# A change to a kernel

A Trainium2 kernel in raw Bass. Each change is traced through the code before it is run; then its result is given, and at the end why.

## The inputs

From the reference program:

~~~python
kernel_name = 'mk_vit_tower_d1_tok_img768_r4_ecd18a'
~~~

The reference program's inputs, by name, type and shape:

~~~text
x: float32 [2, 32, 128, 128]
L0_tok_conv_w: float32 [128, 32, 8, 8]
L0_tok_conv_b: float32 [128]
L0_tok_ln1_g: float32 [2, 128]
L0_tok_ln1_b: float32 [2, 128]
L0_tok_qkv_w: float32 [2, 128, 1536]
L0_tok_out_w: float32 [2, 512, 128]
L0_tok_out_b: float32 [2, 128]
L0_tok_ln2_g: float32 [2, 128]
L0_tok_ln2_b: float32 [2, 128]
L0_tok_ff1_w: float32 [2, 128, 512]
L0_tok_ff1_b: float32 [2, 512]
L0_tok_ff2_w: float32 [2, 512, 128]
L0_tok_ff2_b: float32 [2, 128]
L0_tok_lnf_g: float32 [128]
L0_tok_lnf_b: float32 [128]
L0_tok_head_w: float32 [128, 192]
L0_tok_head_b: float32 [192]
L0_attn_W_qkv: float32 [192, 576]
L0_attn_W_out: float32 [192, 192]
L0_attn_b_out: float32 [192]
L0_ffn_w_fc: float32 [768, 192]
L0_ffn_b_fc: float32 [768]
L0_ffn_w_proj: float32 [192, 768]
L0_ffn_b_proj: float32 [192]
L0_ffn_alpha_e: float32 [3]
L0_ffn_alpha_r: float32 [3]
~~~

## The kernel

This version passes the check below. Parts that the changes do not touch are left out, as marked.

~~~python
from contextlib import ExitStack
import numpy as np
import concourse.bass as bass
from concourse import mybir
F32 = mybir.dt.float32
F32R = mybir.dt.float32r
U8 = mybir.dt.uint8
ALU = mybir.AluOpType
ACT = mybir.ActivationFunctionType
AX_X = mybir.AxisListType.X
P = 128
IMAGES, LAYERS = 2, 2
CHANNELS, SIDE, PATCH = 32, 128, 8
TOKENS = (SIDE // PATCH) ** 2
TILES = TOKENS // P
D = 128
# ... lines 17 to 27 left out
EPC = EP // P
H3, D3 = 12, 16
HMAX = 768
HC = HMAX // P
# ... lines 32 to 36 left out
STEPS = IMAGES * LAYERS
V_ORDER = (0, 2, 1, 3, 4, 6, 5, 7)
COL = {}
for _name, _n in (("ln1_g", LAYERS), ("ln1_b", LAYERS), ("ln2_g", LAYERS), ("ln2_b", LAYERS),
                  ("ff1_b", LAYERS * FC), ("lnf_g", 1), ("lnf_b", 1), ("b_fc", HC)):
# ... lines 42 to 44 left out
for _name, _n in (("out_b", LAYERS * D), ("ff2_b", LAYERS * D), ("head_b", E), ("b_out", E), ("b_proj", E)):
# ... lines 46 to 53 left out
FC_MIX, PROJ_MIX, BIAS_MIX = 0, EPC * HSEG, EPC * HSEG + HC * (ESEG + 1)
# ... lines 55 to 59 left out
def build(nc, small, embed0, patches1, qkv_w, rest_w, rows, mix, fc_w, proj_w, head_w, aqkv_w, aout_w, out):
    with ExitStack() as ctx:
# ... lines 62 to 80 left out
        qkvw = [sb(f"qkvw{l}", [P, 3 * INNER]) for l in range(LAYERS)]
# ... lines 82 to 86 left out
        qkvw_parts = [parts(f"qkvw{l}", [P, 3 * INNER]) for l in range(LAYERS)]
        ff1w_parts = [parts(f"ff1w{l}", [P, FF]) for l in range(LAYERS)]
        aqkvw_parts = parts("aqkvw", [P, EPC, 3 * E])
        fcw_parts = parts("fcw", [P, EPC, HMAX])
        restw = [sb(f"restw{l}", [P, PAIRS * D + FF + FC * D]) for l in range(LAYERS)]
# ... lines 92 to 94 left out
        projw_raw = sb("projw_raw", [P, HC, E])
# ... lines 96 to 104 left out
        proj_mix = coef[:, PROJ_MIX:BIAS_MIX].rearrange("p (c s) -> p c s", c=HC)
        bias_mix = coef[:, BIAS_MIX:NMIX]
        fcw = fcw_raw
        projw = projw_raw
        fcb = sb("fcb", [P, HC])
# ... lines 110 to 152 left out
        hid3 = [patches1_sb[:, HC * i:HC * (i + 1), :] for i in range(IMAGES)]
# ... lines 154 to 159 left out
        bank = [ctx.enter_context(nc.psum_tensor(f"bank{i}", [P, 512], F32)) for i in range(8)]
        KB, QB, VB = bank[0:2], bank[2:4], bank[4:6]
        SB_, CB = bank[6], bank[7]
        EMB = [KB, [SB_, CB]]
        XB, WB = [VB[0], QB[1]], [VB[1], SB_]
        FF2, FF2_LAST = KB, VB
        HB = [KB[0], SB_]
        T3, T4 = [KB[1], KB[0]], [SB_, CB]
        FB = [[SB_, CB, KB[0]], [KB[0], KB[1], SB_]]
        loaded = {n: sem(f"loaded_{n}") for n in (
            ["small", "mix", "rows", "fc", "proj", "head", "aqkv", "aout", "qkv1"]
            + [f"embed{j}" for j in range(CONV_PIECES)] + [f"second{j}" for j in range(SECOND_PIECES)]
            + [f"qkv0_{n}" for n in "qkv"] + [f"rest{l}" for l in range(LAYERS)])}
# ... lines 173 to 176 left out
        split_hi, split_lo = ({n: sem(f"{n}_{part}") for n in ("qkv0_q", "qkv0_k", "qkv0_v", "qkv1", "ff1_0", "ff1_1", "aqkv", "fc")}
                              for part in ("hi", "lo"))
        fc_mixed = sem("fc_mixed")
        mixed_weights = sem("mixed_weights")
        conv_done = sem("conv_done")
        x_ready = sems("x_ready")
        moments, rstd_ready, xn_ready, turned, tile0_ready, tile1_ready, norm_ready, yT_lo_ready = (
            sems(n) for n in ("moments", "rstd_ready", "xn_ready", "turned", "tile0_ready", "tile1_ready",
                              "norm_ready", "yT_lo_ready"))
# ... lines 186 to 198 left out
        x_mid, ff1_done, hid_ready, ff2_done, x_new = (
            sems(n) for n in ("x_mid", "ff1_done", "hid_ready", "ff2_done", "x_new"))
# ... lines 201 to 205 left out
        head_done, qk3_done, v3_done, qk3m_ready, qk3e_ready, qk3_ready, v3_ready = (
            sem(n) for n in ("head_done", "qk3_done", "v3_done", "qk3m_ready", "qk3e_ready", "qk3_ready", "v3_ready"))
# ... lines 208 to 213 left out
        def LN1(l):
            return 2 * l
        def LN2(l):
            return 2 * l + 1
        LNF, LN3, LN4 = 2 * LAYERS, 2 * LAYERS + 1, 2 * LAYERS + 2
        TURNED = {LNF: 3 * LAYERS + 1, LN3: 3 * LAYERS + 3, LN4: 3 * LAYERS + 5}
        TURNED.update({LN1(l): 3 * l + 2 for l in range(LAYERS)})
        TURNED.update({LN2(l): 3 * l + 3 for l in range(LAYERS)})
        LOW = {LN3: 2 * LAYERS + 1, LN4: 2 * LAYERS + 2}
        LOW.update({n: n + 1 for n in range(2 * LAYERS)})
        XN = {n: TILES * n for n in range(LN4 + 1)}
        HALVES = [SB_, CB]
        def hi3_count(i, n):
            return IMAGES * (n - LN3) + i + 1
# ... lines 228 to 230 left out
        def _(sp):
# ... lines 232 to 259 left out
            sp.dma_start(fcw_raw, fc_w).then_inc(loaded["fc"], 16)
# ... lines 261 to 266 left out
        def _(pe):
            PARTS = {"high": (0, 0), "weight_low": (1, 0), "low": (0, 1)}
            def ends(which, n, chunks):
                return {"start": which == "high" and n == 0, "stop": which == "low" and n == chunks - 1}
# ... lines 271 to 296 left out
            def turn_norm1(i, l, banks):
                for t in range(TILES):
                    pe.wait_ge(xn_ready[i], XN[LN1(l)] + t + 1)
                    nc.tensor.transpose(banks[t][:, t * P:(t + 1) * P], xn[i][:, t, 0:D], ident).then_inc(turned[i], 1)
            def turn_norm(i, n, dst):
                for t in range(TILES):
                    pe.wait_ge(xn_ready[i], XN[n] + t + 1)
                    mm = nc.tensor.transpose(dst[:, t * P:(t + 1) * P], xn[i][:, t, 0:D], ident)
                mm.then_inc(turned[i], 1)
            def turn_norm3(i, n, banks):
                for c in range(EPC):
                    rows = (P, REST)[c]
                    for t in range(TILES):
                        pe.wait_ge(xn_ready[i], XN[n] + t + 1)
                        mm = nc.tensor.transpose(banks[c][0:rows, t * P:(t + 1) * P], xn[i][:, t, c * P:c * P + rows], ident)
                    mm.then_inc(turned[i], 1)
# ... lines 313 to 317 left out
            def k_chunk(l, i, c):
                k_part(l, i, c, "high")
                k_part(l, i, c, "weight_low")
                return k_part(l, i, c, "low")
# ... lines 322 to 367 left out
            def ff1_part(l, i, c, which):
                dst = (SB_ if c < 2 else CB)
# ... lines 370 to 372 left out
            def ff1(l, i):
# ... lines 374 to 380 left out
                pe.wait_ge(yT_lo_ready[i], LOW[LN2(l)])
                ff1_part(l, i, 0, "low")
                ff1_part(l, i, 1, "high")
                ff1_part(l, i, 1, "weight_low")
                ff1_part(l, i, 1, "low").then_inc(ff1_done[i], 1)
                ff1_part(l, i, 2, "low")
                ff1_part(l, i, 3, "high")
                ff1_part(l, i, 3, "weight_low")
                ff1_part(l, i, 3, "low").then_inc(ff1_done[i], 1)
            def ff2(l, i, banks):
                for c, t in ((0, 0), (0, 1), (1, 1), (1, 0), (2, 0), (3, 0), (2, 1), (3, 1)):
                    pe.wait_ge(hid_ready[i], FC * l + c + 1)
                    mm = nc.tensor.matmul(banks[t][:, 0:D], hid[i][:, c, t * P:(t + 1) * P],
                                          ff2w(l, c), start=(c == 0), stop=(c == FC - 1))
                    if c == FC - 1:
                        mm.then_inc(ff2_done[i], 1)
            def head(i):
                pe.wait_ge(loaded["head"], 16)
                pe.wait_ge(norm_ready[i], 2 * LAYERS + 1)
# ... lines 400 to 411 left out
            def product3(dst, i, which, tokens, weights, at, weight_is_left):
                order = parts3(i, which)
                for k, (y, part, c) in enumerate(order):
                    pair = (y[:, tokens], weights[part][:, c, at])
                    left, right = pair[::-1] if weight_is_left else pair
                    mm = nc.tensor.matmul(dst, left, right, start=(which == "high" and k == 0),
                                          stop=(which == "low" and k == len(order) - 1))
# ... lines 419 to 421 left out
            def v3_part(i, t, which):
                return product3(VB[t][:, 0:E], i, which, slice(t * P, (t + 1) * P), aqkvw_parts, slice(2 * E, 3 * E), False)
            def wait_norm3(i, n):
                pe.wait_ge(hi3_ready[0], hi3_count(i, n))
            def wait_norm3_low(i, n):
                pe.wait_ge(yT_lo_ready[i], LOW[n])
            def qk3(i):
                pe.wait_ge(split_lo["aqkv"], EPC)
                pe.wait_ge(end_zeroed, 2)
                wait_norm3(i, LN3)
                qk3_part(i, 0, "high")
                qk3_part(i, 1, "high")
                wait_norm3_low(i, LN3)
                for t in range(TILES):
                    qk3_part(i, t, "low").then_inc(qk3_done, 1)
# ... lines 437 to 472 left out
            def fc3_part(i, hc, which):
                return product3(FB[i][hc // 2][:, (hc % 2) * TOKENS:(hc % 2 + 1) * TOKENS], i, which, slice(0, TOKENS),
                                fcw_parts, slice(hc * P, (hc + 1) * P), True)
            def fc3_chunk(i, hc):
                fc3_part(i, hc, "high")
                return fc3_part(i, hc, "low")
            def proj3(i, c, tiles=range(TILES)):
                pe.wait_ge(hid3_ready, HC * i + c + 1)
                for t in tiles:
                    mm = nc.tensor.matmul(QB[t][:, 0:E], hid3[i][:, c, t * P:(t + 1) * P],
                                          projw[:, c, :], start=(c == 0), stop=(c == HC - 1))
                    if c == HC - 1:
                        mm.then_inc(proj_done, 1)
            warm_up(CB)
# ... lines 487 to 491 left out
            for s in range(STEPS):
# ... lines 493 to 502 left out
                k_part(l, i, 2, "weight_low")
                k_part(l, i, 0, "weight_low")
                if s == 0:
                    conv(1, 7, 8)
                pe.wait_ge(yT_lo_ready[i], LOW[LN1(l)])
                k_part(l, i, 2, "low")
                k_chunk(l, i, 3).then_inc(k_done[i], 1)
                k_part(l, i, 0, "low")
                k_chunk(l, i, 1).then_inc(k_done[i], 1)
                q_part(l, i, 1, "high")
                if l == 0:
                    pe.wait_ge(split_lo["qkv0_q"], 1)
                q_part(l, i, 0, "weight_low")
                q_part(l, i, 0, "low").then_inc(q_done[i], 1)
                q_part(l, i, 1, "weight_low")
                q_part(l, i, 1, "low").then_inc(q_done[i], 1)
                if s == 0:
                    conv(1, 8, 9)
                if l == 0:
                    pe.wait_ge(split_lo["qkv0_v"], 1)
                if s:
                    pe.wait_ge(x_mid[ip], TILES * (lp + 1))
                v_part(l, i, 1, "high")
                v_part(l, i, 0, "high")
                if s:
                    turn_norm(ip, LN2(lp), SB_)
                v_part(l, i, 0, "weight_low")
                v_part(l, i, 0, "low").then_inc(v_done[i], 1)
                v_part(l, i, 1, "weight_low")
                v_part(l, i, 1, "low").then_inc(v_done[i], 1)
                turn_k(l, i)
                if s:
                    ff1(lp, ip)
                else:
                    conv(1, 9, 13)
                for t in range(TILES):
                    context(l, i, t)
                if s:
                    ff2(lp, ip, FF2)
                else:
                    conv(1, 13, KCONV)
                turn_q(l, i, 0)
                if s == 0:
                    pe.wait_ge(x_ready[1], TILES)
                context_out(l, i)
                turn_q(l, i, 1)
                attend(l, i, 0)
                if s < STEPS - 1:
                    turn_norm1(1 - i, (s + 1) // 2, HALVES)
                else:
                    turn_norm(0, LNF, CB)
                attend(l, i, 1)
# ... lines 555 to 571 stand in the diff
            turn_q3(0)
            turn_norm3(1, LN3, T3)
            attend3(0)
            qk3(1)
            v3_part(1, 0, "high")
            v3_part(1, 0, "low").then_inc(v3_done, 1)
            pe.wait_ge(h2_ready[0], 1)
            v3_part(1, 1, "high")
            turn_norm3(0, LN4, T4)
            v3_part(1, 1, "low").then_inc(v3_done, 1)
            k3_over_tokens(1)
            context3(1)
            pe.wait_ge(split_lo["fc"], EPC)
            wait_norm3(0, LN4)
            wait_norm3_low(0, LN4)
            fc3_chunk(0, 0)
            fc3_chunk(0, 2)
            context_out3(1)
            turn_q3(1)
            fc3_chunk(0, 1).then_inc(fc_done, 1)
            fc3_chunk(0, 3).then_inc(fc_done, 1)
            attend3(1)
            fc3_chunk(0, 4)
            fc3_chunk(0, 5).then_inc(fc_done, 1)
            pe.wait_ge(mixed_weights, 2)
            for c in range(4):
                proj3(0, c)
            turn_norm3(1, LN4, T4)
            for c in range(4, HC):
                proj3(0, c)
            wait_norm3(1, LN4)
            for hc in (0, 2):
                fc3_part(1, hc, "high")
            wait_norm3_low(1, LN4)
            fc3_part(1, 0, "low")
            fc3_chunk(1, 1).then_inc(fc_done, 1)
            fc3_part(1, 2, "low")
            fc3_chunk(1, 3).then_inc(fc_done, 1)
            fc3_chunk(1, 4)
            pe.wait_ge(outs_ready[0], TILES)
            proj3(1, 0)
            fc3_chunk(1, 5).then_inc(fc_done, 1)
            for c in range(1, 4):
                proj3(1, c)
            for t in range(TILES):
                for c in range(4, HC):
                    proj3(1, c, (t,))
        @block.vector
        def _(dve):
            def add_moments(i, n, src, t, width, ready, count):
                dve.wait_ge(ready, count)
                if n in (LN1(0), LN3):
# ... lines 624 to 633 left out
            def norm_apply(i, n, src, width):
                dve.wait_ge(rstd_ready[i], n + 1)
                for t in range(TILES):
                    nc.vector.tensor_scalar(xn[i][:, t, 0:width], src[:, t, 0:width], mv[i][:, t, 0:1],
                                            rstd[i][:, t:t + 1], ALU.subtract, ALU.mult).then_inc(xn_ready[i], 1)
            def normf_centre(i):
                for t in range(TILES):
                    dve.wait_ge(moments[i], 2 * TILES * LNF + TILES + t + 1)
# ... lines 642 to 648 left out
            def norm1_tile0(i, l, bankof):
                g, b = col("ln1_g", l), col("ln1_b", l)
                dve.wait_ge(turned[i], TURNED[LN1(l)] - 1)
                nc.vector.tensor_scalar(yT_hi[i][:, 0:P], bankof[:, 0:P], g, b, ALU.mult, ALU.add).then_inc(tile0_ready[i], 1)
                nc.vector.tensor_scalar(yT[i][:, 0:P], bankof[:, 0:P], g, b, ALU.mult, ALU.add).then_inc(tile0_ready[i], 1)
            def norm1_low(i, l):
                dve.wait_ge(tile0_ready[i], 2 * l + 2)
                dve.wait_ge(tile1_ready[i], 2 * l + 2)
                nc.vector.tensor_tensor(yT_lo[i][:], yT[i][:], yT_hi[i][:].bitcast(F32),
                                        ALU.subtract).then_inc(yT_lo_ready[i], 1)
            def norm2_low(i, l):
                dve.wait_ge(norm_ready[i], 2 * l + 2)
                nc.vector.tensor_tensor(yT_lo[i][:], yT[i][:], yT_hi[i][:].bitcast(F32),
                                        ALU.subtract).then_inc(yT_lo_ready[i], 1)
# ... lines 663 to 666 left out
            def norm3_low(i, n, c, bankof):
# ... lines 668 to 670 left out
                else:
                    nc.vector.tensor_tensor(yT3_end[i][REST:P, :], bankof[0:REST, 0:TOKENS],
                                            yT3_end[i][0:REST, :].bitcast(F32), ALU.subtract).then_inc(yT_lo_ready[i], 1)
# ... lines 674 to 739 left out
            def add_attention(l, i, t):
# ... lines 741 to 743 left out
                nc.vector.tensor_tensor(x[i][:, t, :], VB[t][:, 0:D], xb[i][:, t, :], ALU.add).then_inc(x_mid[i], 1)
            def add_ff(l, i, t, banks):
# ... lines 746 to 748 left out
                nc.vector.tensor_tensor(x[i][:, t, :], banks[t][:, 0:D], xb[i][:, t, :], ALU.add).then_inc(x_new[i], 1)
            def h_from_head(i, t):
                dve.wait_ge(headb_ready, 1)
                dve.wait_ge(rstd_ready[i], LNF + 1)
# ... lines 753 to 755 left out
            def phi3_min(i, t):
                dve.wait_ge(qk3_done, TILES * i + t + 1)
                nc.vector.tensor_scalar(qk3m[i][:, t, :], QB[t][:, 0:2 * E], 0.0, None,
                                        ALU.min).then_inc(qk3m_ready, 1)
            def phi3_sum(i, t):
                dve.wait_ge(qk3e_ready, TILES * i + t + 1)
                nc.vector.scalar_tensor_tensor(out=qk3[i][:, t, :], in0=QB[t][:, 0:2 * E], scalar=0.0,
                                               in1=qk3e[i][:, t, :], op0=ALU.max, op1=ALU.add).then_inc(qk3_ready, 1)
# ... lines 764 to 790 left out
            def v3_to_sbuf(i, t):
                dve.wait_ge(v3_done, TILES * i + t + 1)
# ... lines 793 to 814 left out
            for w in (aqkvw_parts[1], fcw_parts[1]):
# ... lines 816 to 819 left out
            norm_stats(0, LN1(0), x[0], D, x_ready[0], 1, 1)
            norm_apply(0, LN1(0), x[0], D)
            weight_low_part("qkv0_k", 1, qkvw[0][:, THIRDS["k"]], qkvw_parts[0][0][:, THIRDS["k"]],
                            qkvw_parts[0][1][:, THIRDS["k"]])
            norm1_tile0(0, 0, VB[0])
            norm1_low(0, 0)
            for s in range(STEPS):
                l, i = divmod(s, IMAGES)
                lp, ip = divmod(s - 1, IMAGES)
                k_max(l, i, 1)
                k_max(l, i, 0)
                if s:
                    norm_apply(ip, LN2(lp), x[ip], D)
                q_max(l, i, 0)
                q_max(l, i, 1)
                q_shift(l, i, 0)
                q_shift(l, i, 1)
                k_to_sbuf(l, i, 0)
                k_to_sbuf(l, i, 1)
                v_to_sbuf(l, i, 1)
                q_sum(l, i, 0)
                k_inverse_sum(l, i)
                q_inverse_sum(l, i, 0)
                context_part(l, i)
                q_sum(l, i, 1)
                context_blocks(l, i)
                q_inverse_sum(l, i, 1)
                if s:
                    for t in range(TILES):
                        add_ff(lp, ip, t, FF2)
                        add_moments(ip, LN1(lp + 1), x[ip], t, D, x_new[ip], TILES * lp + t + 1)
                    for t in range(TILES):
                        close_moments(ip, LN1(lp + 1), t, D, t + 1)
                else:
                    for t in range(TILES):
                        x_from_conv(1, t)
                    norm_stats(1, LN1(0), x[1], D, x_ready[1], 1, 1)
                    mix_masks()
                context_scaled(l, i, 1)
                if s < STEPS - 1:
                    norm_apply(1 - i, LN1((s + 1) // 2), x[1 - i], D)
                else:
                    normf_centre(0)
                if s == 0:
                    mix_sum()
                add_attention(l, i, 0)
                if s < STEPS - 1:
                    norm1_tile0(1 - i, (s + 1) // 2, SB_)
                    norm1_low(1 - i, (s + 1) // 2)
                add_moments(i, LN2(l), x[i], 0, D, x_mid[i], TILES * l + 1)
                add_attention(l, i, 1)
                close_moments(i, LN2(l), 0, D, 1)
# ... lines 872 to 895 stand in the diff
            q3_times_k_sum(0)
            kv3_masked(0)
            k3_denominator(0)
            k3_guard(0)
            z3_from_denominator(0)
            z3_apply(0)
            norm_apply(1, LN3, h[1], E)
            norm3_high(1, LN3, 0, T3[0])
            for c in range(EPC):
                norm3_low(1, LN3, c, T3[c])
            add_attention3(0)
            norm_stats(0, LN4, h[0], E, h2_ready[0], 1, 0)
            for t in range(TILES):
                phi3_min(1, t)
            norm_apply(0, LN4, h[0], E)
            for t in range(TILES):
                phi3_sum(1, t)
            v3_to_sbuf(1, 1)
            for c in range(EPC):
                norm3_low(0, LN4, c, T4[c])
            q3_times_k_sum(1)
            kv3_masked(1)
            k3_denominator(1)
            k3_guard(1)
            z3_from_denominator(1)
            z3_apply(1)
            q3_to_sbuf(1)
            add_attention3(1)
            norm_stats(1, LN4, h[1], E, h2_ready[1], 1, 0)
            norm_apply(1, LN4, h[1], E)
            norm3_high(1, LN4, 0, T4[0])
            for c in range(EPC):
                norm3_low(1, LN4, c, T4[c])
            add_ff3(0)
            add_ff3(1)
        @block.scalar
        def _(act):
            def load_table(func):
                nc.scalar.activation(table_in[:], minus_half[:], func).then_inc(table_loaded, 1)
            def norm1_tile1(i, l, bankof):
                g, b = col("ln1_g", l), col("ln1_b", l)
                at = slice(P, 2 * P)
                act.wait_ge(turned[i], TURNED[LN1(l)])
                nc.scalar.activation(yT_hi[i][:, at], bankof[:, at], ACT.Identity, bias=b, scale=g).then_inc(tile1_ready[i], 1)
                nc.scalar.activation(yT[i][:, at], bankof[:, at], ACT.Identity, bias=b, scale=g).then_inc(tile1_ready[i], 1)
            def norm2_high(i, l, bankof):
                act.wait_ge(turned[i], TURNED[LN2(l)])
                nc.scalar.activation(yT_hi[i][:], bankof[:, 0:TOKENS], ACT.Identity, bias=col("ln2_b", l),
                                     scale=col("ln2_g", l)).then_inc(norm_ready[i], 1)
            def norm2_full(i, l, bankof):
                act.wait_ge(turned[i], TURNED[LN2(l)])
                nc.scalar.activation(yT[i][:], bankof[:, 0:TOKENS], ACT.Identity, bias=col("ln2_b", l),
                                     scale=col("ln2_g", l)).then_inc(norm_ready[i], 1)
            def normf(i, bankof):
                act.wait_ge(turned[i], TURNED[LNF])
# ... lines 951 to 953 left out
                rows = (P, REST)[c]
                nc.scalar.activation((yT3_hi, yT3_end)[c][i][0:rows, :], bankof[0:rows, 0:TOKENS],
                                     ACT.Copy).then_inc(hi3_ready[c], 1)
            def q3_to_sbuf(i):
                act.wait_ge(qz3_turned, i + 1)
                nc.scalar.activation(qzT3[i][:].rearrange("p c t -> p (c t)"),
                                     QB[0][0:EC, 0:ECH * TOKENS], ACT.Copy).then_inc(qzT3_ready, 1)
            def weight_high_part(name, raw, hi):
                nc.scalar.activation(hi, raw, ACT.Copy).then_inc(split_hi[name], 1)
            def k_exp(l, i):
                for c in (2, 3, 0, 1):
                    act.wait_ge(nkmax_ready[i], 2 * l + 2 - c // 2)
                    nc.scalar.activation(kexp[i][:, c, :], KB[c // 2][:, (c % 2) * TOKENS:(c % 2 + 1) * TOKENS],
                                         ACT.Exp, bias=nkmax[i][:, c:c + 1],
                                         accum_out=ksum[i][:, c:c + 1]).then_inc(kexp_ready[i], 1)
            def q_exp(l, i, t):
                act.wait_ge(qsub_ready, TILES * step(l, i) + t + 1)
                nc.scalar.activation(q[i][:, t, :], q[i][:, t, :], ACT.Exp).then_inc(qexp_ready, 1)
            def v_to_sbuf(l, i, t):
                act.wait_ge(v_done[i], TILES * l + t + 1)
                nc.scalar.activation(vtok[i][:, t, :], VB[t][:], ACT.Copy, scale=DH ** -0.5).then_inc(vtok_even_ready[i], 1)
            def context_scaled(l, i, c):
                act.wait_ge(cw_done[i], l + 1)
                act.wait_ge(rksum_ready[i], l + 1)
                if c == 3:
                    act.wait_ge(cw1_ready[i], l + 1)
                nc.scalar.activation(cw[i][:, c, :], WB[c % 2][:, (c // 2) * D:(c // 2 + 1) * D], ACT.Copy,
                                     scale=rksum[i][:, c:c + 1]).then_inc(cw_ready[i], 1)
            def q_to_sbuf(l, i, t):
                act.wait_ge(q_turned[i], TILES * l + t + 1)
                nc.scalar.activation(qT[i][:, t, :], QB[t][:], ACT.Copy).then_inc(qT_ready[i], 1)
            def gelu(l, i):
                for c in range(FC):
                    act.wait_ge(ff1_done[i], 2 * l + c // 2 + 1)
                    src = (SB_ if c < 2 else CB)
                    nc.scalar.activation(hid[i][:, c, :], src[:, (c % 2) * TOKENS:(c % 2 + 1) * TOKENS], ACT.Gelu,
                                         bias=col("ff1_b", l * FC + c)).then_inc(hid_ready[i], 1)
            def phi3_exp(i, t):
                act.wait_ge(qk3m_ready, TILES * i + t + 1)
                nc.scalar.activation(qk3e[i][:, t, :], qk3m[i][:, t, :], ACT.Exp).then_inc(qk3e_ready, 1)
            def v3_to_sbuf(i, t):
                act.wait_ge(v3_done, TILES * i + t + 1)
                nc.scalar.activation(v3[i][:, t, :], VB[t][:, 0:E], ACT.Copy).then_inc(v3_ready, 1)
            def context3_to_sbuf(i):
                act.wait_ge(cw3_done, i + 1)
                nc.scalar.activation(cw3[i][:].rearrange("p c e -> p (c e)"), VB[0][0:EC, 0:ECH * E],
                                     ACT.Copy).then_inc(cw3_ready, 1)
            def gelu3(i):
                act.wait_ge(mixed_weights, 1)
                for hc in range(HC):
                    act.wait_ge(fc_done, HC // 2 * i + hc // 2 + 1)
                    src = FB[i][hc // 2]
                    nc.scalar.activation(hid3[i][:, hc, :], src[:, (hc % 2) * TOKENS:(hc % 2 + 1) * TOKENS],
                                         ACT.Gelu_apprx_tanh, bias=fcb[:, hc:hc + 1]).then_inc(hid3_ready, 1)
            act.wait_ge(consts_set, 2)
            load_table(ACT.Exp)
            for n in "qk":
                act.wait_ge(loaded[f"qkv0_{n}"], 16)
                weight_high_part(f"qkv0_{n}", qkvw[0][:, THIRDS[n]], qkvw_parts[0][0][:, THIRDS[n]])
            norm1_tile1(0, 0, VB[1])
            act.wait_ge(loaded["qkv0_v"], 16)
            weight_high_part("qkv0_v", qkvw[0][:, THIRDS["v"]], qkvw_parts[0][0][:, THIRDS["v"]])
            for s in range(STEPS):
                l, i = divmod(s, IMAGES)
                lp, ip = divmod(s - 1, IMAGES)
                k_exp(l, i)
                if s == 0:
                    act.wait_ge(loaded["rest0"], 16)
                    weight_high_part("ff1_0", ff1w_all(0), ff1w_parts[0][0][:])
                if s:
                    norm2_high(ip, lp, SB_)
                    norm2_full(ip, lp, SB_)
                v_to_sbuf(l, i, 0)
                for t in range(TILES):
                    q_exp(l, i, t)
                if s == 0:
                    act.wait_ge(loaded["qkv1"], 16)
                    for third in (1, 0, 2):
                        at = slice(third * INNER, (third + 1) * INNER)
                        weight_high_part("qkv1", qkvw[1][:, at], qkvw_parts[1][0][:, at])
                if s:
                    gelu(lp, ip)
                    if s < STEPS - 1:
                        load_table(ACT.Exp)
                q_to_sbuf(l, i, 0)
                for c in (0, 2, 3):
                    context_scaled(l, i, c)
                q_to_sbuf(l, i, 1)
                if s < STEPS - 1:
                    norm1_tile1(1 - i, (s + 1) // 2, CB)
                if s == 1:
                    act.wait_ge(loaded["rest1"], 16)
                    weight_high_part("ff1_1", ff1w_all(1), ff1w_parts[1][0][:])
                if s == 2:
                    act.wait_ge(loaded["aqkv"], 16)
                    weight_high_part("aqkv", aqkvw, aqkvw_parts[0][:])
                if s == STEPS - 1:
                    normf(0, CB)
                if s >= 2:
                    act.wait_ge(fc_mixed, s - 1)
                    weight_high_part("fc", fcw[:, s - 2, :], fcw_parts[0][:, s - 2, :])
            norm2_high(1, 1, QB[0])
            norm2_full(1, 1, QB[0])
            gelu(1, 1)
            load_table(ACT.Exp)
            phi3_exp(0, 0)
            normf(1, CB)
            phi3_exp(0, 1)
            for t in range(TILES):
                v3_to_sbuf(0, t)
            context3_to_sbuf(0)
            q3_to_sbuf(0)
            norm3_high(1, LN3, 1, T3[1])
            phi3_exp(1, 0)
            v3_to_sbuf(1, 0)
            phi3_exp(1, 1)
            for c in range(EPC):
                norm3_high(0, LN4, c, T4[c])
            load_table(ACT.Gelu_apprx_tanh)
            context3_to_sbuf(1)
            gelu3(0)
            norm3_high(1, LN4, 1, T4[1])
            gelu3(1)
        @block.gpsimd
        def _(pool):
            def rsqrt(i, n):
                pool.wait_ge(moments[i], 2 * TILES * (n + 1))
                nc.gpsimd.tensor_tensor(rstd[i][:], mv[i][:, :, 1], minus_half[:], ALU.pow).then_inc(rstd_ready[i], 1)
            def after_norm(i, n):
                pool.wait_ge(xn_ready[i], XN[n] + TILES)
            def norm2_low(i, l):
                pool.wait_ge(norm_ready[i], 2 * l + 2)
                nc.gpsimd.tensor_tensor(yT_lo[i][:], yT[i][:], yT_hi[i][:].bitcast(F32),
                                        ALU.subtract).then_inc(yT_lo_ready[i], 1)
            def add_bias(i, name, l, ready, count):
                pool.wait_ge(loaded["rows"], 16)
                pool.wait_ge(ready, count)
                at = ROW[name] + l * D
                nc.gpsimd.tensor_tensor(xb[i][:], x[i][:], rows_sb[:, at:at + D].unsqueeze(1).to_broadcast([P, TILES, D]),
                                        ALU.add).then_inc(xb_ready[i], 1)
            def normalise_q(l, i, t):
                pool.wait_ge(rqsum_ready, TILES * step(l, i) + t + 1)
                nc.gpsimd.tensor_tensor(qn[i][:, t, :].rearrange("p (h d) -> p h d", h=HEADS),
                                        q[i][:, t, :].rearrange("p (h d) -> p h d", h=HEADS),
                                        rqsum[i][:, t, :].unsqueeze(2).to_broadcast([P, HEADS, DH]),
                                        ALU.mult).then_inc(qn_ready[i], 1)
            def add_bias3(i, row, ready, count):
                pool.wait_ge(ready, count)
                nc.gpsimd.tensor_tensor(hb[i][:], h[i][:], row.unsqueeze(1).to_broadcast([P, TILES, E]),
                                        ALU.add).then_inc(hb_ready[i], 1)
            def mix_biases():
                pool.wait_ge(mixing, 3)
                pool.wait_ge(loaded["rows"], 16)
                b_fc = small_sb[:, P + EC + COL["b_fc"][0]:P + EC + COL["b_fc"][0] + HC]
                nc.gpsimd.tensor_tensor(fcb[:], proj_mix[:, :, ESEG], b_fc, ALU.mult)
                b_proj = rows_sb[:, ROW["b_proj"]:ROW["b_proj"] + E].rearrange("p (s n) -> p s n", n=SEG)
                nc.gpsimd.tensor_tensor(projb[:].rearrange("p (s n) -> p s n", n=SEG), b_proj,
                                        bias_mix.unsqueeze(2).to_broadcast([P, ESEG, SEG]),
                                        ALU.mult).then_inc(mixed_weights, 1)
            def mix_fc(c):
                pool.wait_ge(mixing, 3)
                pool.wait_ge(loaded["fc"], 16)
                view = fcw[:, c, :].rearrange("p (s n) -> p s n", n=SEG)
                nc.gpsimd.tensor_tensor(view, view, fc_mix[:, c, :].unsqueeze(2).to_broadcast([P, HSEG, SEG]),
                                        ALU.mult).then_inc(fc_mixed, 1)
            def mix_proj(first, last):
                pool.wait_ge(loaded["proj"], 16)
                for c in range(first, last):
                    view = projw[:, c, :].rearrange("p (s n) -> p s n", n=SEG)
                    part = nc.gpsimd.tensor_tensor(view, view,
                                                   proj_mix[:, c, 0:ESEG].unsqueeze(2).to_broadcast([P, ESEG, SEG]),
                                                   ALU.mult)
                    if c == HC - 1:
                        part.then_inc(mixed_weights, 1)
            def weight_low_part(name, n, raw, hi, lo):
                pool.wait_ge(split_hi[name], n)
                nc.gpsimd.tensor_tensor(lo, raw, hi.bitcast(F32), ALU.subtract).then_inc(split_lo[name], 1)
            def third(w, n):
                at = (1, 0, 2)[n] * INNER
                return w[:, at:at + INNER]
            def qkv1_low_part(n):
                weight_low_part("qkv1", n + 1, third(qkvw[1], n), third(qkvw_parts[1][0], n), third(qkvw_parts[1][1], n))
            def aqkv_low_part(c):
                rows = slice(0, (P, REST)[c])
                weight_low_part("aqkv", 1, aqkvw[rows, c, :], aqkvw_parts[0][rows, c, :], aqkvw_parts[1][rows, c, :])
            def fc_low_part(c):
                rows = slice(0, (P, REST)[c])
                weight_low_part("fc", c + 1, fcw[rows, c, :], fcw_parts[0][rows, c, :], fcw_parts[1][rows, c, :])
            b_out = rows_sb[:, ROW["b_out"]:ROW["b_out"] + E]
            pool.wait_ge(loaded["small"], 16)
            pool.wait_ge(consts_set, 2)
            rsqrt(0, LN1(0))
            after_norm(0, LN1(0))
            for n in "qv":
                weight_low_part(f"qkv0_{n}", 1, qkvw[0][:, THIRDS[n]], qkvw_parts[0][0][:, THIRDS[n]],
                                qkvw_parts[0][1][:, THIRDS[n]])
            for s in range(STEPS):
                l, i = divmod(s, IMAGES)
                lp, ip = divmod(s - 1, IMAGES)
                if l == 0:
                    add_bias(i, "out_b", 0, x_ready[i], TILES)
                else:
                    add_bias(i, "out_b", l, x_new[i], TILES * l)
                if s == 0:
# ... lines 1158 to 1164 stand in the diff
                        qkv1_low_part(1)
                    if s == 2:
                        weight_low_part("ff1_1", 1, ff1w_all(1), ff1w_parts[1][0][:], ff1w_parts[1][1][:])
                    if s == 3:
                        aqkv_low_part(0)
                    norm2_low(ip, lp)
# ... lines 1171 to 1200 stand in the diff
            add_bias3(1, projb[:], h2_ready[1], 1)
def _chunks(w, rows):
    return np.ascontiguousarray(w.reshape(w.shape[0] // rows, rows, w.shape[1]).transpose(1, 0, 2))
def _ends_twice(w):
    return np.concatenate([w, w[P:]])
def kernel(**inputs):
    import concourse.bacc as bacc
    from concourse.bass_utils import run_bass_kernel_spmd
    a = {k: np.asarray(v) for k, v in inputs.items()}
    T = "L0_tok_"
    g = SIDE // PATCH
    xt = a["x"].reshape(IMAGES, CHANNELS, g, PATCH, g, PATCH).transpose(0, 1, 3, 5, 2, 4)
    xt = xt.reshape(IMAGES, KCONV * P, TOKENS)
    convT = a[T + "conv_w"].reshape(D, KCONV * P).T
    embed0 = _chunks(np.concatenate([convT, xt[0]], axis=1), P)
    patches1 = _chunks(xt[1], P)
    cols = [a[T + n] for n in ("ln1_g", "ln1_b", "ln2_g", "ln2_b")]
    cols += [a[T + "ff1_b"].reshape(LAYERS * FC, P), a[T + "lnf_g"][None], a[T + "lnf_b"][None],
             a["L0_ffn_b_fc"].reshape(HC, P)]
    headmask = np.zeros((P, EC), np.float32)
    headmask[:EC] = np.kron(np.eye(EC // D3, dtype=np.float32), np.ones((D3, D3), np.float32))
    first_row = np.concatenate([a["L0_ffn_alpha_e"], a["L0_ffn_alpha_r"], a[T + "conv_b"]])
    small = np.concatenate([np.eye(P, dtype=np.float32), headmask, np.concatenate(cols).T,
                            np.broadcast_to(first_row, (P, NALPHA + D))], axis=1)
    rows = np.concatenate([a[T + "out_b"].reshape(-1), a[T + "ff2_b"].reshape(-1), a[T + "head_b"],
                           a["L0_attn_b_out"], a["L0_ffn_b_proj"]])[None]
    qkv_w = a[T + "qkv_w"].copy()
    qkv_w[:, :, 2 * INNER:] = qkv_w[:, :, 2 * INNER:].reshape(LAYERS, D, HEADS, DH)[:, :, V_ORDER].reshape(LAYERS, D, INNER)
    out_w = a[T + "out_w"].reshape(LAYERS, HEADS, DH, D)[:, V_ORDER].reshape(LAYERS, INNER, D)
    rest = [np.concatenate([_chunks(out_w[l], P).reshape(P, -1), a[T + "ff1_w"][l],
                            _chunks(a[T + "ff2_w"][l], P).reshape(P, -1)], axis=1) for l in range(LAYERS)]
    mask_h = np.array([[u < r * e for u in range(HMAX)] for e in EMBED for r in RATIO], np.uint8).T
    mask_e = np.array([[u < e for u in range(E)] for e in EMBED for r in RATIO], np.uint8).T
    masks = np.zeros((P, NMIX, MIX), np.uint8)
    in_e = _ends_twice(mask_e).reshape(EPC, P, 1, MIX).transpose(1, 0, 2, 3)
    masks[:, FC_MIX:PROJ_MIX] = (in_e * mask_h[::SEG]).reshape(P, -1, MIX)
    in_h = mask_h.reshape(HC, P, 1, MIX).transpose(1, 0, 2, 3)
    seg_e = np.concatenate([mask_e[::SEG], np.ones((1, MIX), np.uint8)])
    masks[:, PROJ_MIX:BIAS_MIX] = (in_h * seg_e).reshape(P, -1, MIX)
    masks[:, BIAS_MIX:] = mask_e[::SEG]
    host = {
        "small": small, "embed0": embed0, "patches1": patches1,
        "qkv_w": qkv_w, "rest_w": np.stack(rest), "rows": rows,
        "mix": masks,
        "fc_w": _chunks(_ends_twice(a["L0_ffn_w_fc"].T), P), "proj_w": _chunks(a["L0_ffn_w_proj"].T, P),
        "head_w": a[T + "head_w"], "aqkv_w": _chunks(_ends_twice(a["L0_attn_W_qkv"]), P),
        "aout_w": _chunks(a["L0_attn_W_out"], EC),
    }
    host = {k: np.ascontiguousarray(v) for k, v in host.items()}
    nc = bacc.Bacc("TRN2", target_bir_lowering=False, num_devices=1)
    args = {k: nc.dram_tensor(f"in_{k}", v.shape, U8 if v.dtype == np.uint8 else F32, kind="ExternalInput").ap()
# ... lines 1252 to 1257 left out
~~~

## The check

Each version is built for the chip and then run in the instruction-level simulator with its race detector on. The run must end, and the outputs must be finite and agree with the reference within bounds. A version can fail by a data race, a semaphore race, a deadlock, NaN or inf, wrong values, a read of memory that it has not written, or a refusal by the build. The simulator fills memory that was never written with NaN and refuses most reads of bytes that still belong to an earlier tile. The race detector takes semaphore waits and drains, with what follows from them, as order. Queue order serves between TensorE's matmuls and transposes, except in the row-tile case below; on another engine it does not order a compute instruction's write after an earlier compute instruction's read, whatever the distance. It also counts as data races, when nothing orders them, two engines on one PSUM bank and 32-partition quadrant, reads included; two matmuls from different row tiles of one tiling mode into one bank and quadrant; and two Pool instructions in which different Q7 cores both read or both write the same 16 partitions, the cores being counted from each operand's start partition. A wait on an engine's compute instruction covers its earlier compute instructions. Most reads of SBUF or PSUM bytes last written under another tensor's name are refused, padding included.

## Change 1, to the kernel above

~~~diff
--- before.py
+++ after.py
@@ -555,17 +555,16 @@
             offset_through_head()
             head(0)
             turn_norm(1, LN2(1), QB[0])
+            turn_norm3(0, LN3, T3)
             ff1(1, 1)
-            turn_norm3(0, LN3, T3)
-            ff2(1, 1, FF2_LAST)
             qk3(0)
-            turn_norm(1, LNF, CB)
-            pe.wait_ge(x_new[1], TILES * LAYERS)
             v3_part(0, 0, "high")
             v3_part(0, 0, "low").then_inc(v3_done, 1)
             v3_part(0, 1, "high")
+            v3_part(0, 1, "low").then_inc(v3_done, 1)
+            ff2(1, 1, FF2_LAST)
+            turn_norm(1, LNF, CB)
             head(1)
-            v3_part(0, 1, "low").then_inc(v3_done, 1)
             k3_over_tokens(0)
             context3(0)
             context_out3(0)
@@ -872,24 +871,24 @@
                 add_moments(i, LN2(l), x[i], 1, D, x_mid[i], TILES * l + 2)
                 close_moments(i, LN2(l), 1, D, 3)
             head_bias()
-            norm_apply(1, LN2(1), x[1], D)
             for t in range(TILES):
                 h_from_head(0, t)
             norm_stats(0, LN3, h[0], E, h_ready[0], 1, 1)
-            norm2_low(1, 1)
+            norm_apply(1, LN2(1), x[1], D)
             norm_apply(0, LN3, h[0], E)
             for c in range(EPC):
                 norm3_high(0, LN3, c, T3[c])
             for c in range(EPC):
                 norm3_low(0, LN3, c, T3[c])
+            norm2_low(1, 1)
+            phi3_min(0, 0)
+            phi3_min(0, 1)
+            for t in range(TILES):
+                phi3_sum(0, t)
             for t in range(TILES):
                 add_ff(1, 1, t, FF2_LAST)
             norm_stats(1, LNF, x[1], D, x_new[1], TILES + 1, 1)
             normf_centre(1)
-            phi3_min(0, 0)
-            phi3_min(0, 1)
-            for t in range(TILES):
-                phi3_sum(0, t)
             for t in range(TILES):
                 h_from_head(1, t)
             norm_stats(1, LN3, h[1], E, h_ready[1], 1, 1)
@@ -1158,7 +1157,12 @@
                     weight_low_part("ff1_0", 1, ff1w_all(0), ff1w_parts[0][0][:], ff1w_parts[0][1][:])
                 else:
                     if s == 1:
+                        pool.wait_ge(yT_lo_ready[1], LOW[LN1(0)])
                         qkv1_low_part(0)
+                    if s == 2:
+                        mix_fc(0)
+                    if s == 3:
+                        fc_low_part(0)
                     rsqrt(ip, LN2(lp))
                     after_norm(ip, LN2(lp))
                     if s == 1:
@@ -1171,30 +1175,31 @@
                     add_bias(ip, "ff2_b", lp, x_mid[ip], TILES * (lp + 1))
                     if s == 1:
                         qkv1_low_part(2)
-                    else:
-                        mix_fc(s - 2)
-                        mix_proj(s - 2, s - 1)
+                    if s == 2:
+                        mix_fc(1)
+                    if s == 3:
+                        aqkv_low_part(1)
                 for t in range(TILES):
                     normalise_q(l, i, t)
                 rsqrt(1 - i, LN1((s + 1) // 2))
-                after_norm(1 - i, LN1((s + 1) // 2))
-            aqkv_low_part(1)
+                if s < STEPS - 1:
+                    after_norm(1 - i, LN1((s + 1) // 2))
             rsqrt(1, LN2(1))
-            after_norm(1, LN2(1))
-            add_bias(1, "ff2_b", 1, x_mid[1], TILES * LAYERS)
             rsqrt(0, LN3)
             after_norm(0, LN3)
-            fc_low_part(0)
+            add_bias(1, "ff2_b", 1, x_mid[1], TILES * LAYERS)
             fc_low_part(1)
             rsqrt(1, LNF)
             add_bias3(0, b_out, h_ready[0], TILES)
-            mix_biases()
-            mix_proj(2, HC)
+            mix_proj(0, 2)
             rsqrt(1, LN3)
             after_norm(1, LN3)
+            mix_proj(2, 4)
             add_bias3(1, b_out, h_ready[1], TILES)
             rsqrt(0, LN4)
             after_norm(0, LN4)
+            mix_biases()
+            mix_proj(4, HC)
             add_bias3(0, projb[:], h2_ready[0], 1)
             rsqrt(1, LN4)
             after_norm(1, LN4)
~~~

### Trace

1. The diff, in order.
 - PE tail: `turn_norm3(0, LN3, T3)` moves before `ff1(1, 1)`. `ff2(1, 1, FF2_LAST)` and `turn_norm(1, LNF, CB)` move behind all four `v3_part(0, ...)` calls. `pe.wait_ge(x_new[1], TILES * LAYERS)` is removed. Banks: KB, QB, VB, SB_, CB.
 - DVE tail: `norm_apply(1, LN2(1))` moves behind `norm_stats(0, LN3)`, `norm2_low(1, 1)` moves behind `norm3_low(0)`, and `phi3_min(0, ·)` and `phi3_sum(0, ·)` move ahead of `add_ff(1, 1, ·)` and `normf_centre(1)`.
 - Pool loop: a wait on `yT_lo_ready[1]` at s=1, `mix_fc(0)` and `mix_fc(1)` at s=2, `fc_low_part(0)` and `aqkv_low_part(1)` at s=3.
 - Pool tail: two `after_norm` calls go, and `mix_proj` and `mix_biases` are spread out.
 - ACT has no hunk.

2. PE, `turn_norm3(0, LN3, T3)` before `ff1`. T3 is [KB[1], KB[0]], and HB is [KB[0], SB_]. Does the transpose overwrite head results in KB[0] before `h_from_head(0, ·)` reads them? The transpose waits `xn_ready[0]` at XN[LN3]+t+1 = 11 and 12. Those counts come from DVE `norm_apply(0, LN3)`, which stands behind both `h_from_head(0, t)` in the DVE list. The wait covers those reads. `ff1` into SB_ comes after the same wait on PE.

3. Does the new start of the tail make progress? PE: `head(0)`, then `turn_norm(1, LN2(1), QB[0])`, which needs `xn_ready[1]` for LN2(1).
 - DVE reaches it after `h_from_head(0)` and `norm_stats(0, LN3)`, and needs rstd from Pool `rsqrt(1, LN2(1))`, the first line of the Pool tail.
 - `rsqrt(0, LN3)` follows, needing only the moments of `norm_stats(0, LN3)`. DVE `norm_apply(0, LN3)` then runs.
 - PE `turn_norm3(0)` raises `turned[0]`, DVE `norm3_high` and `norm3_low` run, then `norm2_low(1, 1)` once ACT has done `norm2_high(1, 1, QB[0])` and `norm2_full`.
 - PE `ff1(1, 1)` is then fed, and ACT runs `gelu(1, 1)`.
No circle so far.

4. PE `qk3(0)`. It needs `split_lo["aqkv"]` at EPC = 2. Pool gives one count per `aqkv_low_part(0)` and `(1)`, both now in s=3, after ACT's `weight_high_part("aqkv", ...)` of s=2. `wait_norm3_low` needs LOW[LN3] = 5. `norm3_low` and the earlier low parts feed it on DVE before `phi3_min`. QB[0] was last read by `norm2_full(1, 1, QB[0])`, and `ff1` waits `yT_lo_ready[1]` at LOW[LN2(1)] = 4, which DVE raises only after `norm_ready[1]` 4. So the write into QB is ordered, and `qk3_done` reaches 1 and 2.

5. DVE now runs `phi3_min(0, 0)` and `phi3_min(0, 1)`: `qk3m_ready` goes to 1 and 2. Then `phi3_sum(0, t)`, whose first line is `dve.wait_ge(qk3e_ready, TILES * i + t + 1)`: 1 for t=0, 2 for t=1. Who raises it to 2? Only `phi3_exp` on ACT increments `qk3e_ready` in the printed code. The ACT list, unchanged, is: `gelu(1, 1)`, `load_table(ACT.Exp)`, `phi3_exp(0, 0)`, `normf(1, CB)`, `phi3_exp(0, 1)`. So count 1 arrives, and count 2 needs `normf(1, CB)` to pass first.

6. `normf(1, CB)` begins with `act.wait_ge(turned[i], TURNED[LNF])`, with TURNED[LNF] = 3·2+1 = 7 on `turned[1]`. What has raised `turned[1]` by then?
 - Each LN1 turn through `turn_norm1` gives 2 and each LN2 turn gives 1, over two layers 6 in all; TURNED[LN2(1)] = 3+3 = 6 agrees.
 - The seventh is `turn_norm(1, LNF, CB)` on PE, which waits `xn_ready[1]` at XN[LNF]+1 = 9 and 10.
 - Counts 1 to 8 come from LN1(0), LN2(0), LN1(1) and LN2(1). For counts 9 and 10 the list offers only `normf_centre(1)`; its increment line is left out, but no other listed call for image 1 is left before LN3.

7. Where is `normf_centre(1)` now? In the DVE list it stands behind `phi3_sum(0, t)`, `add_ff(1, 1, t, FF2_LAST)` and `norm_stats(1, LNF, ...)`. DVE is stopped at `phi3_sum(0, 1)`. The Trainium skill gives VectorE and ScalarE strict FIFO queues, so neither engine steps over its waiting instruction. The circle is:
 - DVE `phi3_sum(0, 1)` waits ACT `phi3_exp(0, 1)`.
 - ACT stands at `normf(1, CB)` and waits PE `turn_norm(1, LNF, CB)`.
 - PE waits DVE `normf_centre(1)`, behind `phi3_sum(0, 1)`.
Could another route raise `qk3e_ready` or `turned[1]`? `phi3_exp(1, ·)` and `turn_norm3(1, LN3, T3)` come later still on their own queues. None does. In the old list, `phi3_sum(0, ·)` stood behind `normf_centre(1)`, which kept the chain open.

8. PE, `ff2(1, 1, FF2_LAST)` behind `v3_part(0, ·)`. FF2_LAST is VB, and v3 of image 0 lies in VB[t][:, 0:E]. ACT reads it in `v3_to_sbuf(0, t)`, behind `normf(1, CB)`. `ff2` waits only `hid_ready[1]`, from `gelu(1, 1)`, and overwrites columns 0 to 127 of v3 before the read. This is a second fault and would give wrong values, but the read lies behind the circle and is never reached.

9. Pool, first half. At s=1 the wait on `yT_lo_ready[1]` is for LOW[LN1(0)] = 1, raised by DVE `norm1_low(1, 0)` in s=0: met. At s=2 `mix_fc(0)` and `mix_fc(1)` bring `fc_mixed` to 2; ACT asks for 1 at s=2 and 2 at s=3. `fc_low_part(0)` at s=3 asks for `split_hi["fc"]` 1, raised by ACT at the end of s=2. Does that ACT instruction depend on Pool at s=3? It needs only `fc_mixed` 1, so Pool moves on.

10. Pool, removed `after_norm(1, LN2(1))`. It kept the rewrite of `rstd[1]` behind `norm_apply`. `rsqrt(1, LNF)` waits `moments[1]` at 2·2·5 = 20, which DVE raises behind `norm_apply(1, LN2(1))`, so the write is covered. The removed `after_norm(0, LNF)` closes likewise: `rsqrt(0, LN3)` waits moments raised behind `h_from_head(0, ·)`. `mix_biases` still raises `mixed_weights` before `mix_proj(4, HC)`, as `gelu3` needs.

11. Weighing. The circle of steps 5 to 7 holds on every schedule, since it needs only each queue's order and printed waits (with one increment in left-out lines). The VB overwrite of step 8 is real but comes after the stop. No unordered access was found ahead of it. The forecast is that the run stops with DVE, ACT and PE waiting on each other.

Verdict before the run: it deadlocks (chance of passing: 2 in 100).

### Result

The version deadlocked.

~~~text
DeadlockException: Deadlock detected!
simulate(): machine quiescent with 27 timeline(s) still parked — deadlock:
  core 0 I-1336: parked on SemWait { wait: SyncWait { sync_type: semaphore, id: 240, ant_name: Some("qk3e_ready"), wait_mode: sem_ge_imm, wait_value: Some(2), wait_reg: None }, receive_overhead_ns: 7 }
  core 0 I-1669: parked on SemWait { wait: SyncWait { sync_type: semaphore, id: 156, ant_name: Some("turned1"), wait_mode: sem_ge_imm, wait_value: Some(7), wait_reg: None }, receive_overhead_ns: 8 }
  core 0 I-1831: parked on SemWait { wait: SyncWait { sync_type: semaphore, id: 150, ant_name: Some("moments1"), wait_mode: sem_ge_imm, wait_value: Some(20), wait_reg: None }, receive_overhead_ns: 35 }
[cut]
~~~

## Trying a fix

Steps 5 to 7 found it: `qk3e_ready` 2 is DVE's wait, `turned1` 7 ACT's, `moments1` 20 Pool's `rsqrt(1, LNF)`; the message is cut. `phi3_exp(0, 1)` must precede `normf(1, CB)`. Step 8's overwrite needs free banks: KB. Likewise `projb` is read without a wait after the moved `mix_biases`.

~~~diff
--- before.py
+++ after.py
@@ -163,5 +163,5 @@
         EMB = [KB, [SB_, CB]]
         XB, WB = [VB[0], QB[1]], [VB[1], SB_]
-        FF2, FF2_LAST = KB, VB
+        FF2, FF2_LAST = KB, KB
         HB = [KB[0], SB_]
         T3, T4 = [KB[1], KB[0]], [SB_, CB]
@@ -1057,6 +1057,6 @@
             load_table(ACT.Exp)
             phi3_exp(0, 0)
+            phi3_exp(0, 1)
             normf(1, CB)
-            phi3_exp(0, 1)
             for t in range(TILES):
                 v3_to_sbuf(0, t)
@@ -1201,4 +1201,5 @@
             mix_biases()
             mix_proj(4, HC)
+            pool.wait_ge(mixed_weights, 2)
             add_bias3(0, projb[:], h2_ready[0], 1)
             rsqrt(1, LN4)
~~~

`phi3_exp(0, 1)` then needs only `phi3_min(0, 1)`, so the circle opens. KB is free at `ff2`: `ff1` waits for `norm2_low(1, 1)`, behind all reads of T3, and `turn_norm(1, LNF, CB)` waits behind `add_ff` before `k3_over_tokens(0)` and `context3(0)` reuse KB. The Pool wait is met by earlier Pool instructions. The main risk is buffers shared in left-out lines, which the earlier phi3 work or low parts could touch; a pass is likely. Chance of passing: 77 in 100.

The patched version passed the check.

The run confirms that the three edits pass together; no edit was tested alone, and the patched version was not run on a chip. The patch cures the fault and keeps the change's PE and DVE order, but puts `normf(1, CB)` behind `phi3_exp(0, 1)`. With VB kept, a wait on `v3_ready` before `ff2` would not serve in this order: ACT raises `v3_ready` behind `normf(1, CB)`, which waits for PE's `turn_norm(1, LNF, CB)`, and that stands behind `ff2`. Such a wait would also need `v3_to_sbuf(0, t)` ahead of `normf(1, CB)` on ACT. Which banks the calls `k3_over_tokens(0)` and `context3(0)` write stands in left-out lines, so the try's remark on their reuse of KB rests on them. Whether the Pool wait was needed is unproven.

## Why change 1 failed

The deciding rule is queue order: the Trainium skill ("TensorE: Matmul & The Clock Gate") calls ScalarE and VectorE strict FIFO, and the code supplies the waits. Before the change, `normf_centre(1)` stood ahead of `phi3_min` and `phi3_sum` on DVE, so ACT's `normf(1, CB)` could pass first; VB was guarded by PE's wait on `x_new[1]`. A chip would hang too (not run).

The trace in hindsight. The forecast was right, and steps 5 to 7 decided it. The parked `moments1` wait fits the count computed in step 10. Some statements are false:

- Step 11 says that the overwrite "comes after the stop". By the printed order PE's `ff2` precedes `turn_norm(1, LNF, CB)`, where step 7 parks PE, so the overwrite of VB precedes the stop; the read alone is never reached. The patched version puts this `ff2` in KB.
- Step 4 has the earlier low parts feed `yT_lo_ready[0]` on DVE, but image 0's two LN2 counts come from Pool's `norm2_low(ip, lp)` at s=1 and s=3.
- Step 1 puts both removed `after_norm` calls in the Pool tail, but one stands in the loop and is skipped at s=3 alone.

Step 10 missed `add_bias3(0, projb[:], ...)` directly behind `mix_biases()` and `mix_proj(4, HC)` on Pool, with no semaphore wait that covers the write of `projb`. The patched version adds one; no run shows whether the check asks for it. Step 6 rested on a left-out increment, and said so.

To carry over. When a block of waits moves ahead of other work on one in-order queue, follow each wait to its producer's queue and check that nothing ahead of that producer needs, directly or through a further queue, the work now left behind, here `phi3_sum` moved ahead of `normf_centre`.
